# A change to a kernel

A Trainium2 kernel in raw Bass. Each change is traced through the code before it is run; then its result is given, and at the end why.

## The inputs

From the reference program:

~~~python
kernel_name = 'mk_adaln_ffn_d2_seqx_r8_da0e74'
~~~

The reference program's inputs, by name, type and shape:

~~~text
x: float32 [128, 32, 128]
fside_BxS_0: float32 [128, 32]
cond_1024: float32 [128, 128]
L0_ffn_gate_weight: float32 [8, 128]
L0_ffn_gate_bias: float32 [8]
L0_ffn_up_weights: float32 [8, 64, 128]
L0_ffn_down_weights: float32 [8, 128, 64]
L0_ffn_shared_up_weight: float32 [256, 128]
L0_ffn_shared_down_weight: float32 [128, 256]
L1_cond_Wz: float32 [256, 128]
L1_cond_bz: float32 [128]
L1_cond_Wr: float32 [256, 128]
L1_cond_br: float32 [128]
L1_cond_Wh: float32 [256, 128]
L1_cond_bh: float32 [128]
L1_cond_Wp: float32 [128, 128]
L1_cond_bp: float32 [128]
L1_ffn_ln1_w: float32 [128]
L1_ffn_ln1_b: float32 [128]
L1_ffn_w_qkv: float32 [128, 384]
L1_ffn_w_proj: float32 [128, 128]
L1_ffn_ln2_w: float32 [128]
L1_ffn_ln2_b: float32 [128]
L1_ffn_gate_w: float32 [128, 8]
L1_ffn_gate_b: float32 [8]
L1_ffn_w1: float32 [8, 128, 512]
L1_ffn_w2: float32 [8, 512, 128]
~~~

## The kernel

This version passes the check below. Parts that the changes do not touch are left out, as marked.

~~~python
import concourse.bass as bass
from concourse import mybir
from contextlib import ExitStack
F32 = mybir.dt.float32
BF16 = mybir.dt.bfloat16
I32 = mybir.dt.int32
ALU = mybir.AluOpType
ACT = mybir.ActivationFunctionType
AX = mybir.AxisListType
P = 128
B, N, D = 128, 32, 128
T = B * N
G = T // P
BG = P // N
MU, TOL, EPS, ITERS = 0.1, 1e-9, 1e-12, 31
class Memory:
    def __init__(self, nc, ctx):
        self.nc, self.ctx = nc, ctx
    def sb(self, name, shape, dt=F32):
        return self.ctx.enter_context(self.nc.sbuf_tensor(name, shape, dt))
    def ps(self, name, shape, dt=F32):
        return self.ctx.enter_context(self.nc.psum_tensor(name, shape, dt))
    def sem(self, name):
        return self.ctx.enter_context(self.nc.semaphore(name))
class Chain:
    def __init__(self, eng, sem, start=0):
        self.eng, self.sem, self.n = eng, sem, start
    def step(self, ins):
        ins.then_inc(self.sem, 1)
        self.n = self.n + 1
        self.eng.wait_ge(self.sem, self.n)
class Constants:
    def __init__(self, mem):
        self.ident = mem.sb("ident", [P, P])
        self.ones = mem.sb("ones", [P, P])
GROUPS_S = 4
TG = G // GROUPS_S
TI = TG // BG
def sinkhorn(nc, io, consts, K, KT, u_last, v_last, early, late, x_n):
# ... lines 40 to 61 stand in the diff
        den_v = mem.sb("den_v", [P, NG, D])
        den_u = mem.sb("den_u", [P, NG, BG * 33])
        inv_u = mem.sb("inv_u", [P, NG, TG])
        held_u = mem.sb("held_u", [P, NG, TG])
        u_hist = mem.sb("u_hist", [P, (ITERS + 3) * G])
        v_hist = mem.sb("v_hist", [P, (ITERS + 2) * B])
        u_diff = mem.sb("u_diff", [P, G])
        over = mem.sb("over", [P, 2, G])
        still = mem.sb("still", [1, 2, ITERS])
        stop = mem.sb("stop", [1, 1])
        stop_i = mem.sb("stop_i", [1, 1], I32)
        moved = mem.sb("moved", [P, ITERS, NG])
        ps_g = [mem.ps(f"ps_g{k}", [P, 512]) for k in range(NG)]
        ps_v = [t[:, 0:D] for t in ps_g]
# ... lines 76 to 95 stand in the diff
            return v_pad[:, h].rearrange("p c (i w) -> p c i w", w=WIDE)[:, :, :, 0:BG]
# ... lines 97 to 108 stand in the diff
                sp.dma_start(early.wp[:], io["gru_wp"]).then_inc(early.gru_in, 16)
                sp.dma_start(early.bias[:], io["gru_b"]).then_inc(early.gru_in, 16)
                sp.dma_start(early.h_in[:], io["cond_t"]).then_inc(early.gru_in, 16)
                sp.dma_start(early.up[:], io["up0_t"]).then_inc(early.ffn_in, 16)
                sp.dma_start(early.down[:], io["down0_t"].rearrange("(j p) d -> p j d", p=P)).then_inc(early.ffn_in, 16)
                sp.dma_start(x_n[:], io["x_nt"]).then_inc(early.ffn_in, 16)
                sp.dma_start(early.gate_w[:], io["gate_w0_t"]).then_inc(early.gate_in, 16)
                sp.dma_start(early.gate_b[:], io["gate_b0"].broadcast_to([P, 8])).then_inc(early.gate_in, 16)
                sp.dma_start(late.ln1_wb[:], io["ln1_wb"]).then_inc(late.loaded, 16)
                sp.dma_start(late.ln2_wb[:], io["ln2_wb"]).then_inc(late.loaded, 16)
                sp.dma_start(late.gate_w[:], io["gate_w1"]).then_inc(late.loaded, 16)
                sp.dma_start(late.gate_b[:], io["gate_b1"].broadcast_to([P, 8])).then_inc(late.loaded, 16)
                sp.dma_start(late.w_qkv[:].rearrange("p k d -> p (k d)"), io["w_qkv"]).then_inc(late.loaded, 16)
                sp.dma_start(late.w_proj[:, 0:D], io["w_proj"]).then_inc(late.loaded, 16)
            @block.gpsimd
# ... lines 124 to 165 stand in the diff
                    g.tensor_tensor(u_diff[:], u_hist[:, bass.ds(i * TG + G, G)], u_hist[:, bass.ds(i * TG, G)],
                                    ALU.subtract).then_inc(s["diffed"], NG)
                    c = Chain(pool, s["held"], i)
                    for h in range(NG):
                        gs = slice(h * TG, (h + 1) * TG)
                        pool.wait_ge(inv_done, i + h + 1)
                        pool.sem_inc(s["seen"], 1)
                        c.step(g.tensor_scalar(held_u[:, h, :], inv_u[:, h, :], 1.0 / EPS, 0.0, ALU.min, ALU.max))
                        g.tensor_tensor(u_hist[:, bass.ds(i * TG + 2 * G + h * TG, TG)], held_u[:, h, :], r_t[:, gs],
                                        ALU.mult).then_inc(u_kept, 1)
# ... lines 176 to 193 stand in the diff
                    fn(over[:, 1, :], over[:, 0, :], ACT.Relu, bias=neg_tol[:],
                       accum_out=moved[:].rearrange("p t h -> p (t h)")[:, bass.ds(i, 1)]).then_inc(s["judged"], NG)
                    act.wait_ge(s["judged"], i + NG)
# ... lines 197 to 215 stand in the diff
                            t = h * TG + j * TI + i
                            last = mm(ps_v[h][32 * j:32 * j + 32, :], u_pad[:, h, j, 32 * i:32 * i + 32], K[:, t * D:(t + 1) * D],
                                      start=i == 0, stop=i == TI - 1)
                    last.then_inc(v_mm, 1)
                def turn(h):
                    for q in range(4):
                        last = mm(ps_g[h][32 * q:32 * q + 32, 2 * D:2 * D + BW], den_v[:, h, 32 * q:32 * q + 32],
                                  pick[:].rearrange("p c j i -> p (c j i)"), start=True, stop=True)
                    last.then_inc(t_mm, 1)
                def to_rows(h):
                    for i in range(TI):
                        for c in range(BG):
                            b = c * G + h * TG + i * BG
# ... lines 229 to 275 stand in the diff
                for _ in range(14):
                    mm(ps_g[0][:, 0:P], ident[:], ident[:], start=True, stop=True)
            @block.vector
# ... lines 279 to 315 stand in the diff
                    v.reciprocal(diagonal_v(h), ps_t[h]).then_inc(v_ready, 1)
                def turn_back(h, i):
                    dve.wait_ge(u_mm, i + h + 1)
                    v.transpose(den_u[:, h, 0:D], ps_u[h]).then_inc(turned, 1)
                def inverse(h, i):
                    dve.wait_ge(turned, i + h + 1)
                    dve.wait_ge(u_kept, i + h + 1)
                    v.reciprocal(inv_u[:, h, :].rearrange("p (i q) -> p q i", q=BG),
                                 den_u[:, h, :].rearrange("p (q w) -> p q w", w=33)[:, :, 0:TG]
                                 .rearrange("p q (i a) -> p q i a", a=BG)[:, :, :, 0]).then_inc(inv_done, 1)
                def spread(h, i):
# ... lines 327 to 340 stand in the diff
                    turn_back(1, i)
                    spread(0, i)
                    inverse(1, i)
                    turn_back(2, i)
                    spread(1, i)
                    inverse(2, i)
                    spread(2, i)
# ... lines 348 to 357 stand in the diff
                c.step(v.tensor_tensor(still[:, 1, :], still[:, 0, :], rounds[:], ALU.add))
                c.step(v.tensor_reduce(stop[:], still[:, 1, :], AX.X, ALU.min))
                c.step(v.tensor_scalar(stop_i[:], stop[:], float(ITERS), None, ALU.min))
                k = v.value_load(stop_i[0:1, 0:1], min_val=0, max_val=ITERS)
                dve.wait_ge(s["v_kept"], NG * ITERS + NG)
                v.tensor_copy(v_last[:].rearrange("p (c g w) -> p g c w", g=NG, w=TG),
                              v_hist[:, bass.ds(k * B, B)].rearrange("p (g c w) -> p g c w", c=BG, w=TG))
                dve.wait_ge(u_kept, NG * ITERS + NG)
                v.tensor_copy(u_last[:], u_hist[:, bass.ds(k * G + G, G)])
class EarlyWeights:
    def __init__(self, mem):
        self.wx = mem.sb("gru_wx", [P, 3, D])
        self.wh = mem.sb("gru_wh", [P, 3, D])
        self.wp = mem.sb("gru_wp", [P, D])
        self.bias = mem.sb("gru_b", [P, 4])
        self.h_in = mem.sb("h_in", [P, B])
        self.up = mem.sb("up0", [P, 6 * P])
        self.down = mem.sb("down0", [P, 6, D])
# ... lines 376 to 378 left out
        self.gru_in = mem.sem("gru_in")
        self.ffn_in = mem.sem("ffn_in")
        self.gate_in = mem.sem("gate_in")
        self.pref = mem.sem("pref")
class LateWeights:
    COUNT = 6
    def __init__(self, mem):
# ... lines 386 to 395 left out
        self.loaded = mem.sem("late_in")
class Schedule:
    J, JR, STEPS = 6, 4, 4
# ... lines 399 to 402 left out
    LEAD_DOWNS = (0, 1, 6, 7, 2, 3, 4, 5)
    RELUS = 3
    NEXT = 2
    def __init__(self):
        J, STEPS = self.J, self.STEPS
# ... lines 408 to 411 left out
        for t in range(N):
            here = []
# ... lines 414 to 442 left out
        first = [p for p in self.LEAD_DOWNS if not self.shared[p]]
# ... lines 444 to 449 left out
    def count(self, order):
        return {p: k + 1 for k, p in enumerate(order)}
def plan_ffn_gru(nc, io, consts, K, KT, u_last, v_last, pt_n, x_n, x1, ys, early, late, norm, xn_t, setup, tables):
    ident = consts.ident
    E, GE = 8, 4
    CH = 4
    W = 512
# ... lines 457 to 459 left out
    TP = N // PARTS
    Z, R, C = range(3)
    S = Schedule()
    J, JR, STEPS, QS, ORDER = S.J, S.JR, S.STEPS, S.QS, S.ORDER
    SLOTS_H = S.UPS_FIRST
    wx, wh, wp, bias, h_in, up, down = early.wx, early.wh, early.wp, early.bias, early.h_in, early.up, early.down
    gate_w, gate_b, prefer = early.gate_w, early.gate_b, early.prefer
    cw_d = nc.dram_tensor("cw_d", (E, T), F32, kind="Internal").ap()
    with ExitStack() as ctx:
        mem = Memory(nc, ctx)
# ... lines 470 to 502 left out
        LG = st.STEPS
        TAIL = N - LG
# ... lines 505 to 509 left out
        u_turned, u_out, timed, u_mm, pt_ready, l_mm, scored, dve_s, weighed, w_mm, w_first, w_second, w_out, w_back0, w_back1 = (
            mem.sem("p_" + n) for n in ("u_turned", "u_out", "timed", "u_mm", "pt_ready", "l_mm", "scored", "dve", "weighed", "w_mm",
# ... lines 512 to 515 left out
        def held(p):
            k = p % SLOTS_H
            first = SLOTS_H - T // W
# ... lines 519 to 521 left out
        h_mm, y_mm, relu_done, squared, gated, y_read = (
            mem.sem("f_" + n) for n in ("h_mm", "y_mm", "relu_done", "squared", "gated", "y_read"))
        r_mm, r_out, folded_mm = (mem.sem("r_" + n) for n in ("mm", "out", "folded"))
        ps_turn = (ps_h[0], ps_h[1], ps_y[0], ps_y[1])
        gates_mm, c_mm, p_mm, r_done, z_done, c_done, h_done, rh_done, y_done, own = (
            mem.sem("g_" + n) for n in ("gates_mm", "c_mm", "p_mm", "r_done", "z_done", "c_done", "h_done", "rh_done",
                                        "y_done", "own"))
        with nc.Block(no_gpsimd_drain=True) as block:
            @block.sync
            def _(sp):
# ... lines 532 to 545 left out
                for q in range(2, QS):
                    sp.wait_ge(gated, S.last_gate[q - 2])
                    repeat(q)
                    if q == 2:
                        sp.wait_ge(w_second, 4)
                        sp.dma_start(cw_d[:, 4 * W:T], cw_t[:, 4 * W:T]).then_inc(w_out, 16)
                        sp.wait_ge(w_out, 48)
                sp.wait_ge(setup.made, Setup.FILL)
                sp.dma_start(tables.sorted_x.rearrange("(e s) w -> s e w", s=CAP)[0:P],
                             tables.nobody[:, None, :].broadcast_to([P, E_MOE, ROW])).then_inc(tables.filled, 16)
            @block.gpsimd
            def _(pool):
# ... lines 558 to 563 left out
                c.step(g.affine_select(out=block_mask[:], in_=block_mask[:], compare_op=ALU.is_ge, fill=0.0, base=0,
                                       pattern=[[-DK, J4], [-J4 * DK, R4]], channel_multiplier=1))
                c.step(g.affine_select(out=block_mask[:], in_=block_mask[:], compare_op=ALU.is_ge, fill=0.0,
                                       base=DK - 1, pattern=[[DK, J4], [J4 * DK, R4]], channel_multiplier=-1))
                c.step(g.memset(row_mask[:], 1.0))
                c.step(g.affine_select(out=row_mask[:], in_=row_mask[:], compare_op=ALU.is_ge, fill=0.0, base=0,
                                       pattern=[[-N, R4]], channel_multiplier=1))
                c.step(g.affine_select(out=row_mask[:], in_=row_mask[:], compare_op=ALU.is_ge, fill=0.0, base=N - 1,
                                       pattern=[[N, R4]], channel_multiplier=-1))
                g.tensor_copy(vb[:].rearrange("p k b j r e -> p (k b j) r e")[:, :, :, DK],
                              row_mask[:, None, :].broadcast_to([P, 2 * 8 * J4, R4])).then_inc(setup.ones_in, 1)
# ... lines 575 to 582 left out
                c.step(g.affine_select(out=setup.before[:], in_=setup.before[:], compare_op=ALU.is_ge, fill=0.0, base=-1,
                                       pattern=[[1, P]], channel_multiplier=-1))
# ... lines 585 to 607 left out
                for part in range(N // LG):
                    for n in range(part * LG, (part + 1) * LG):
                        keep_step(n)
                    ts = slice(part * LG, (part + 1) * LG)
                    six, gap, total, var = st.six[:, ts, :], st.gap[:, ts], st.total[:, ts], st.var[:, ts]
                    rough, scale, shift = st.rough[:, ts], st.scale[:, ts], st.shift[:, ts]
# ... lines 614 to 635 left out
            def _(pe):
                mm = nc.tensor.matmul
                def spread_u(c):
                    if c >= 2:
                        pe.wait_ge(pt_ready, c - 1)
                    for k in range(STEPS):
                        n = c * STEPS + k
                        last = nc.tensor.transpose(ps_u[c % 2][:, k * B:(k + 1) * B], u_t[:, n:n + 1].broadcast_to([P, P]), ident[:])
                    last.then_inc(u_mm, 1)
                def logits(q):
                    part, first = divmod(q * STEPS, TP)
                    for k in range(STEPS):
                        n = q * STEPS + k
                        last = mm(ps_l[part][:, first + k, :], pt_n[:, n * B:(n + 1) * B], gate_w[:], start=True, stop=True)
                    last.then_inc(l_mm, 1)
                def turn_weights(q):
                    if q >= 4 and q < 7:
                        pe.wait_ge(w_first, q - 3)
                    for k in range(STEPS):
                        last = nc.tensor.transpose(ps_w[q][0:E, k * B:(k + 1) * B], cw[:, q * STEPS + k, :], ident[:])
# ... lines 656 to 686 left out
                for q in range(BG):
                    rows = slice(q * N, (q + 1) * N)
                    last = mm(ps_ut[rows, :], u_last[rows, :], ident[rows, rows], start=True, stop=True)
# ... lines 690 to 729 left out
                def turn_residual(c):
# ... lines 731 to 735 left out
                    for k in range(4):
                        last = nc.tensor.transpose(ps_turn[c % 4][:, k * P:(k + 1) * P],
# ... lines 738 to 743 left out
                def turn_back(pair):
                    pe.wait_ge(st.level, 2 * pair + 2)
                    for k in range(2):
                        last = nc.tensor.transpose(back_at[pair][:, k * B:(k + 1) * B], st.xh[:, (2 * pair + k) % st.SLOTS, :], ident[:])
# ... lines 748 to 789 left out
                def stay_warm(count):
                    for _ in range(count):
                        mm(ps_h[0][:, 0:P], ident[:], ident[:], start=True, stop=True)
# ... lines 793 to 803 left out
            def _(act):
                fn = nc.scalar.activation
# ... lines 806 to 1020 left out
WIDE = D + 8
class FirstNorm:
    STEPS = 4
    SLOTS = 8
# ... lines 1025 to 1032 left out
        self.scale = mem.sb("ln1_scale", [P, N])
# ... lines 1034 to 1047 left out
        self.before = mem.sb("before", [P, P], BF16)
# ... lines 1049 to 1056 left out
        self.eps_in, self.made, self.ones_in, self.carried = (
            mem.sem("t_" + n) for n in ("eps_in", "made", "ones_in", "carried"))
# ... lines 1059 to 1063 left out
TABLE = 32
CAP = P + T
SLOTS = E_MOE * CAP
ROW = 272
RESID, ROOT, SHIFT, TOKEN = WIDE, WIDE + P, WIDE + P + 1, WIDE + P + 2
# ... lines 1069 to 1081 left out
        self.made = mem.sem("tables_made")
# ... lines 1083 to 1088 left out
        self.first = [sum(self.SIZES[:n]) for n in range(len(self.SIZES))]
        self.last = [f + k - 1 for f, k in zip(self.first, self.SIZES)]
def attend_route_experts(nc, io, consts, ys, xn_t, turned_x1, spare, rows, late, setup, tables, sorted_x, w1, w2, w_ready):
    ident, ones = consts.ident, consts.ones
    E = E_MOE
    CB = 8
    NC = B // CB
    GR = CB // BG
    J, R, DK = 4, 4, 8
    DE = DK + 1
# ... lines 1099 to 1103 left out
    PAIR = 2 * S.SIZES[0]
# ... lines 1105 to 1107 left out
    before, every, carry, carry_first, lane = setup.before, setup.every, setup.carry, setup.carry_first, setup.lane
    tile_no, tile_at, places = setup.tile_no, setup.tile_at, setup.places
    made, ones_in, carried = setup.made, setup.ones_in, setup.carried
# ... lines 1111 to 1117 left out
    NEAR = 3
    BATCHES = ((0, 4), (4, 8), (8, EARLY))
# ... lines 1120 to 1122 left out
    with ExitStack() as ctx:
        mem = Memory(nc, ctx)
# ... lines 1125 to 1146 left out
        count = mem.sb("count1", [P, E])
# ... lines 1148 to 1161 left out
        x_t = mem.sb("xT", [P, 2, P])
# ... lines 1163 to 1172 left out
        base = mem.sb("base1", [P, TABLE])
        ps_s = mem.ps("ps_ss", [P, R, 512])
        ps_qk = mem.ps("ps_qk", [P, 2, CT])
        ps_v = mem.ps("ps_vv", [P, 512])
# ... lines 1177 to 1210 left out
        with nc.Block(no_gpsimd_drain=True) as block:
# ... lines 1212 to 1304 left out
            def _(pe):
# ... lines 1306 to 1335 left out
                def turn(c, k):
                    pe.wait_ge(exp_done, c + 1)
                    if past(c, 1):
                        pe.wait_ge(t_out, c * 2)
                    if past(c, 2):
                        pe.wait_ge(x2_done, c - 1)
                    for g, bank in enumerate((ps_t, ps_o)):
                        if g == 1 and not past(c, 1):
                            pe.wait_ge(g_out, 4)
                        if g == 1 and past(c, 1):
                            pe.wait_ge(on_done, c)
                        for j in range(J):
                            last = nc.tensor.transpose(bank[:, j * P:(j + 1) * P],
                                                       prob[:, k, g * J + j].rearrange("p r n -> p (r n)"), ident[:])
                        last.then_inc(t_mm, 1)
                def mix(c, k):
                    pe.wait_ge(t_out, c * 2 + 2)
                    pe.wait_ge(v_out, c + 1)
                    for g in range(GR):
                        for j in range(J):
                            for q in range(BG):
                                at = (g * J + j) * R * DE
                                last = mm(ps_o[32 * q:32 * q + 32, at:at + R * DE], prob_t[:, g, j, q * N:(q + 1) * N],
                                          vb[:, k, g * BG + q, j].rearrange("p r e -> p (r e)"), start=True, stop=True)
                    last.then_inc(o_mm, 1)
                def turn_output(c, k):
# ... lines 1362 to 1366 left out
                    for g in range(GR):
                        last = nc.tensor.transpose(ps_ot[:, g * P:(g + 1) * P], on[:, k, g * P:(g + 1) * P], ident[:])
                    last.then_inc(ot_mm, 1)
                def project_output(c, k):
# ... lines 1371 to 1375 left out
                    for g in range(GR):
                        mm(ps_p[:, g * WIDE:(g + 1) * WIDE], o_t[:, k, g * P:(g + 1) * P], w_proj[:], start=True, stop=False)
                        last = mm(ps_p[:, g * WIDE:(g + 1) * WIDE], ys[:, :, :, GR * c + g], late.turn_gate[:], start=False, stop=True)
                    last.then_inc(p_mm, 1)
                def rank(i):
# ... lines 1381 to 1385 left out
                    for t in range(PAIR):
                        last = mm(ranked[:, t + 1:PAIR + 1, :], every[:], hot[:, t, None, :].broadcast_to([P, PAIR - t, E]),
# ... lines 1388 to 1439 left out
                def up(d):
# ... lines 1441 to 1447 left out
                    for q in range(Q):
                        last = mm(ps_h[d % 2][:, q * P:(q + 1) * P], w1_near[:, d % NEAR, q * P:(q + 1) * P], x_t[:, d % 2, :],
                                  start=True, stop=True)
                    last.then_inc(h_mm, 1)
                def down(d, words):
# ... lines 1453 to 1456 left out
                    for q in range(Q):
                        last = mm(ps_y[d % len(ps_y)][:, 0:D], hid_t[:, d % 2, q, :], w2[:, bass.ds(at + q * D, D)],
# ... lines 1459 to 1487 left out
            def _(act):
                fn = nc.scalar.activation
                act.wait_ge(made, MASKS)
                act.wait_ge(heads, 1)
                def heads_apart(c):
# ... lines 1493 to 1497 left out
                    for j in range(J):
                        last = fn(km[:, :, j, :], bank[:, 1, :].rearrange("p (b n) -> p b n", n=N), ACT.Copy,
                                  scale=head_mask[:, j:j + 1])
# ... lines 1501 to 1504 left out
                def exponential(c):
                    act.wait_ge(sub_done, c + 1)
                    e = prob[:, c % 2].rearrange("p a r n -> p (a r n)")
                    fn(e, e, ACT.Exp, scale=SCALE).then_inc(exp_done, 1)
# ... lines 1509 to 1551 left out
                def level(d):
# ... lines 1553 to 1556 left out
                    fn(xh[:, d % 2, :], xt[:, k, 0:P], ACT.Identity, scale=xt[:, k, ROOT:ROOT + 1],
                       bias=xt[:, k, SHIFT:SHIFT + 1]).then_inc(xh_out, 1)
                def plain(d):
# ... lines 1560 to 1562 left out
                    fn(x_t[:, d % 2, :], ps_x[d % 2][:, 0:P], ACT.Identity, scale=ln2_wb[:, 0:1],
                       bias=ln2_wb[:, 1:2]).then_inc(x_out, 1)
# ... lines 1565 to 1586 left out
            def _(dve):
                v = nc.vector
                tt, ts, stt = v.tensor_tensor, v.tensor_scalar, v.scalar_tensor_tensor
# ... lines 1590 to 1607 left out
                def over_sum(k):
# ... lines 1609 to 1614 left out
                    tt(on[:, k % 2, :].rearrange("p (a d) -> p a d", d=DK), mixed[:, :, 0:DK],
                       inv[:, :, None].broadcast_to([P, A, DK]), ALU.mult).then_inc(on_done, 1)
                def turn_values(k):
                    dve.wait_ge(v_mm, k + 1)
                    if k >= 2:
                        dve.wait_ge(v_out, k - 1)
                    v.transpose(vn[:, k % 2, :], ps_v[:, 0:CT]).then_inc(v_read, 1)
# ... lines 1622 to 1626 left out
                def moments(n):
# ... lines 1628 to 1635 left out
                    tt(var[:, gs], var[:, gs], gap[:, gs], ALU.add).then_inc(summed, 1)
# ... lines 1637 to 1639 left out
                def choose(n):
# ... lines 1641 to 1650 left out
                    tt(hot[:], eq[:, gs, :], top[:, gs, None].broadcast_to(wide), ALU.is_equal).then_inc(hot_done, 1)
                def place(n):
# ... lines 1653 to 1656 left out
                    with nc.allow_low_precision(reason="one nonzero term of each sum"):
                        v.tensor_reduce(tables.slot_i[:, gs], eq[:, gs, :], AX.X, ALU.add).then_inc(slots_done, 1)
                dve.wait_ge(made, MASKS + 1)
# ... lines 1660 to 1679 left out
                dve.wait_ge(made, TABLES)
# ... lines 1681 to 1698 left out
                with nc.allow_low_precision(reason="whole numbers below two to the power of 24"):
                    v.tensor_reduce(tables.early_packed_i[:], digits[:, early].rearrange("p (w k) -> p w k", k=PACK),
                                    AX.X, ALU.add).then_inc(tables.made, 1)
                over_sum(NC - 1)
                def resid_early(n):
                    lo, hi = BATCHES[n]
                    for d in range(lo, hi):
                        dve.wait_ge(loaded[d % SEMS], 16 * (d // SEMS + 1))
                    v.tensor_copy(token_i[:, lo:hi], xt[:, lo:hi, TOKEN]).then_inc(r_out, 1)
                    tt(xt[:, lo:hi, RESID:RESID + D], xt[:, lo:hi, 0:D], xt[:, lo:hi, RESID:RESID + D], ALU.add).then_inc(r_out, 1)
# ... lines 1709 to 1775 left out
                with nc.allow_low_precision(reason="whole numbers below two to the power of 24"):
                    v.tensor_reduce(tables.packed_i[:], digits[:].rearrange("p (w k) -> p w k", k=PACK),
                                    AX.X, ALU.add).then_inc(tables.made, 1)
# ... lines 1779 to 1782 left out
                dve.wait_ge(tables.made, 2)
# ... lines 1784 to 1797 left out
def adaln_ffn(nc, io):
    with ExitStack() as ctx:
# ... lines 1800 to 1804 left out
        buf_d = keep.sb("buf_d", [P, T])
        u_last = keep.sb("u_last", [P, G])
        v_last = keep.sb("v_last", [P, B])
        early, late = EarlyWeights(keep), LateWeights(keep)
        sorted_x = nc.dram_tensor("sorted_x", (SLOTS, ROW), F32, kind="Internal").ap()
        w_ready = keep.sem("w_ready")
        consts = Constants(keep)
        sinkhorn(nc, io, consts, buf_a, buf_b, u_last, v_last, early, late, buf_d)
        ys = buf_a[:].rearrange("p (g q n) -> p q n g", q=BG, n=N)
        x1 = buf_x1[:].rearrange("p (q n g) -> p q n g", q=BG, n=N)
        w1, w2 = buf_x1, buf_b
        tables = Tables(keep, sorted_x)
        with ExitStack() as until:
            setup = Setup(Memory(nc, until))
            xn_t = Memory(nc, until).sb("xn_t", [P, T])[:].rearrange("p (b n) -> p b n", n=N)
            with ExitStack() as first:
                norm = FirstNorm(Memory(nc, first))
                plan_ffn_gru(nc, io, consts, buf_a, buf_b, u_last, v_last, buf_c, buf_d, x1, ys, early, late, norm, xn_t, setup, tables)
            rows = Memory(nc, until).sb("rows", [P, N, ROW])
            attend_route_experts(nc, io, consts, ys, xn_t, buf_d, buf_c, rows, late, setup, tables, sorted_x, w1, w2, w_ready)
def kernel(**inputs):
    import numpy as np
    import concourse.bacc as bacc
    from concourse.bass_utils import run_bass_kernel_spmd as run
    a = {k: np.asarray(v) for k, v in inputs.items()}
    flat = np.ascontiguousarray
    order = [q * (B // BG) + g for g in range(B // BG) for q in range(BG)]
# ... lines 1832 to 1839 stand in the diff
        "gate_w0_t": a["L0_ffn_gate_weight"].T,
        "gate_b0": a["L0_ffn_gate_bias"].reshape(1, -1),
        "up0_t": np.concatenate([a["L0_ffn_up_weights"].reshape(-1, D), a["L0_ffn_shared_up_weight"]]).T,
        "down0_t": np.concatenate([a["L0_ffn_down_weights"].transpose(0, 2, 1).reshape(-1, D),
                                   a["L0_ffn_shared_down_weight"].T]),
        "gru_wx": np.concatenate([w[:D] for w in (wz, wr, wh)]),
        "gru_wh": np.concatenate([w[D:] for w in (wz, wr, wh)]),
        "gru_wp": a["L1_cond_Wp"],
        "gru_b": np.stack([a[f"L1_cond_b{k}"] for k in "zrhp"], 1),
        "ln1_wb": np.stack([a["L1_ffn_ln1_w"], a["L1_ffn_ln1_b"]], 1),
        "ln2_wb": np.stack([a["L1_ffn_ln2_w"], a["L1_ffn_ln2_b"]], 1),
        "w_qkv": a["L1_ffn_w_qkv"],
        "w_proj": a["L1_ffn_w_proj"].reshape(4, 4, 8, D).transpose(1, 0, 2, 3).reshape(D, D),
        "gate_w1": a["L1_ffn_gate_w"],
        "gate_b1": a["L1_ffn_gate_b"].reshape(1, -1),
        "w1": a["L1_ffn_w1"].transpose(1, 0, 2).reshape(P, -1),
        "w2": a["L1_ffn_w2"].reshape(E_MOE, HID // P, P, D).transpose(2, 0, 1, 3).reshape(P, -1),
    }
    laid = {"in_" + k: flat(v) for k, v in laid.items()}
    nc = bacc.Bacc("TRN2", target_bir_lowering=False, num_devices=1)
    io = {k[3:]: nc.dram_tensor(k, v.shape, F32, kind="ExternalInput").ap() for k, v in laid.items()}
    io["out"] = nc.dram_tensor("out", (B, N, D), F32, kind="ExternalOutput").ap()
    adaln_ffn(nc, io)
    return run(nc, [laid], core_ids=[0]).results[0]["out"]
~~~

## The check

Each version is built for the chip and then run in the instruction-level simulator with its race detector on. The run must end, and the outputs must be finite and agree with the reference within bounds. A version can fail by a data race, a semaphore race, a deadlock, NaN or inf, wrong values, a read of memory that it has not written, or a refusal by the build. The simulator fills memory that was never written with NaN and refuses most reads of bytes that still belong to an earlier tile. The race detector takes semaphore waits and drains, with what follows from them, as order. Queue order serves between TensorE's matmuls and transposes, except in the row-tile case below; on another engine it does not order a compute instruction's write after an earlier compute instruction's read, whatever the distance. It also counts as data races, when nothing orders them, two engines on one PSUM bank and 32-partition quadrant, reads included; two matmuls from different row tiles of one tiling mode into one bank and quadrant; and two Pool instructions in which different Q7 cores both read or both write the same 16 partitions, the cores being counted from each operand's start partition. A wait on an engine's compute instruction covers its earlier compute instructions. Most reads of SBUF or PSUM bytes last written under another tensor's name are refused, padding included.

## Change 1, to the kernel above

~~~diff
--- before.py
+++ after.py
@@ -40,22 +40,22 @@
     ident, ones = consts.ident, consts.ones
     NG, W, BW = GROUPS_S, T // GROUPS_S, TG * BG
     WIDE = 36
+    HT, KBANKS = TG // 2, 3
+    HALVES = G // HT
+    ABOVE = TI * BG
+    IDENT, OWN, PADDED, SIDED, READY = 2, 5, 8, 13, 21
     with ExitStack() as ctx:
         mem = Memory(nc, ctx)
-        same_batch = mem.sb("same_batch", [P, P])
         own_batch = mem.sb("own_batch", [P, BG])
-        first_row = mem.sb("first_row", [P, BG])
         neg_tol = mem.sb("neg_tol", [P, 1])
-        floor = mem.sb("floor", [P, 1])
+        side = mem.sb("side", [P, 1])
+        floor = mem.sb("floor", [P, NG])
+        ones_pad = mem.sb("ones_pad", [P, TI * WIDE])
         rounds = mem.sb("rounds", [1, ITERS])
         pick = mem.sb("pick", [P, BG, BG, TI])
         c_t = mem.sb("c_t", [P, B])
         r_t = mem.sb("r_t", [P, G])
-        ksum = mem.sb("ksum", [P, G])
-        kinv = mem.sb("kinv", [P, G])
-        own_sum = mem.sb("own_sum", [P, G])
-        kinv_row = mem.sb("kinv_row", [P, BG, G])
-        r_own = mem.sb("r_own", [P, G, BG])
+        ksum = mem.sb("ksum", [P, NG])
         r_blk = mem.sb("r_blk", [P, G, BG])
         u_pad = mem.sb("u_pad", [P, NG, BG, TI * WIDE])
         v_pad = mem.sb("v_pad", [P, NG, BG, TI * WIDE])
@@ -76,20 +76,13 @@
         ps_u = [t[:, D:2 * D] for t in ps_g]
         ps_t = [t[:, 2 * D:2 * D + BW].rearrange("p (c i q) -> p c i q", c=BG, q=BG) for t in ps_g]
         ps_s = mem.ps("ps_sum", [P, 512])
-        s = {n: mem.sem("s_" + n) for n in ("made", "clear", "x_in0", "x_in1", "x_in2", "x_in3", "x_in4", "xt_in0", "xt_in1",
-                                            "xt_in2", "xt_in3", "cr_in", "k_exp", "kt_exp", "ksums", "kinv_out",
-                                            "sums_mm", "kinv_mm", "kt_scaled", "kt_pooled", "dve", "diffed", "u_read",
-                                            "judged", "overs", "v_kept", "held", "seen", "kdone")}
+        ps_k = [mem.ps(f"ps_k{k}", [P, HT * P]) for k in range(KBANKS)]
+        s = {n: mem.sem("s_" + n) for n in ("made", "clear", "r_in", "c_in", "k_exp", "k_mm", "kt_done", "sums_mm", "summed",
+                                            "floors", "diffed", "u_read", "judged", "overs", "v_kept", "held", "seen", "kdone")}
         v_mm, v_den, t_mm, v_ready, u_mm, turned, inv_done, u_kept = (
             mem.sem("s_" + n) for n in ("v_mm", "v_den", "t_mm", "v_ready", "u_mm", "turned", "inv_done", "u_kept"))
         u_ready = [mem.sem(f"s_u_ready{h}") for h in range(NG)]
-        x_in = [s[f"x_in{c}"] for c in range(NG + 1)]
-        parts = [(h * TG, (h + 1) * TG) for h in range(NG - 1)] + [(G - TG, G - TG // 2), (G - TG // 2, G)]
-        xt_in = [s[f"xt_in{c}"] for c in range(NG)]
-        xv = io["x"].rearrange("(g p) m -> p g m", p=P)
-        Kv = K[:].rearrange("p (g m) -> p g m", m=D)
-        def of_group(t, h):
-            return t.rearrange("p (c g w) -> p c g w", c=BG, g=NG)[:, :, h, :]
+        x_in = [mem.sem(f"s_x_in{k}") for k in range(HALVES)]
         def diagonal_u(h):
             return u_pad[:, h].rearrange("p j (i w) -> p (j i) w", w=WIDE)[:, :, 0:BG]
         def diagonal_v(h):
@@ -97,12 +90,14 @@
         with nc.Block(no_gpsimd_drain=True) as block:
             @block.sync
             def _(sp):
-                for k, (lo, hi) in enumerate(parts):
-                    sp.dma_start(Kv[:, lo:hi, :], xv[:, lo:hi, :]).then_inc(x_in[k], 16)
-                sp.dma_start(r_t[:], io["r_t"]).then_inc(s["cr_in"], 16)
-                sp.dma_start(c_t[:], io["cond_t"]).then_inc(s["cr_in"], 16)
-                for h in range(NG):
-                    sp.dma_start(of_group(KT[:], h), of_group(io["x_t"], h)).then_inc(xt_in[h], 16)
+                def load(k):
+                    cols = slice(k * HT * D, (k + 1) * HT * D)
+                    sp.dma_start(K[:, cols], io["x"][:, cols]).then_inc(x_in[k], 16)
+                load(0)
+                sp.dma_start(r_t[:], io["r_t"]).then_inc(s["r_in"], 16)
+                sp.dma_start(c_t[:], io["cond_t"]).then_inc(s["c_in"], 16)
+                for k in range(1, HALVES):
+                    load(k)
                 sp.wait_ge(u_mm, 2 * NG)
                 sp.dma_start(early.wx[:], io["gru_wx"].rearrange("(g p) d -> p g d", p=P)).then_inc(early.gru_in, 16)
                 sp.dma_start(early.wh[:], io["gru_wh"].rearrange("(g p) d -> p g d", p=P)).then_inc(early.gru_in, 16)
@@ -124,42 +119,35 @@
             def _(pool):
                 g = nc.gpsimd
                 c = Chain(pool, s["made"])
-                for t, width in ((same_batch, N), (own_batch, 1)):
-                    v = t[:].rearrange("p (b n) -> p b n", n=width)
-                    c.step(g.memset(t[:], 1.0))
-                    c.step(g.affine_select(out=v, in_=v, compare_op=ALU.is_ge, fill=0.0, base=0,
-                                           pattern=[[-N, BG], [0, width]], channel_multiplier=1))
-                    c.step(g.affine_select(out=v, in_=v, compare_op=ALU.is_ge, fill=0.0, base=N - 1,
-                                           pattern=[[N, BG], [0, width]], channel_multiplier=-1))
-                c.step(g.memset(first_row[:], 0.0))
-                c.step(g.affine_select(out=first_row[:], in_=first_row[:], compare_op=ALU.not_equal, fill=1.0, base=0,
-                                       pattern=[[-N, BG]], channel_multiplier=1))
-                c.step(g.memset(ones[:], 1.0))
+                c.step(g.memset(ident[:], 0.0))
+                c.step(g.affine_select(out=ident[:], in_=ident[:], compare_op=ALU.not_equal, fill=1.0,
+                                       base=0, pattern=[[-1, P]], channel_multiplier=1))
+                v = own_batch[:].rearrange("p (b n) -> p b n", n=1)
+                c.step(g.memset(own_batch[:], 1.0))
+                c.step(g.affine_select(out=v, in_=v, compare_op=ALU.is_ge, fill=0.0, base=0,
+                                       pattern=[[-N, BG], [0, 1]], channel_multiplier=1))
+                c.step(g.affine_select(out=v, in_=v, compare_op=ALU.is_ge, fill=0.0, base=N - 1,
+                                       pattern=[[N, BG], [0, 1]], channel_multiplier=-1))
+                c.step(g.memset(ones_pad[:], 0.0))
+                for lo in (0, ABOVE):
+                    c.step(g.tensor_copy(ones_pad[:].rearrange("p (i w) -> p i w", w=WIDE)[:, :, lo:lo + BG],
+                                         own_batch[:, None, :].broadcast_to([P, TI, BG])))
+                c.step(g.memset(side[:], EPS))
+                for q in range(BG):
+                    c.step(g.memset(side[32 * q:32 * q + ABOVE, :], -EPS))
                 c.step(g.memset(pick[:], 0.0))
-                c.step(g.affine_select(out=pick[:], in_=pick[:], compare_op=ALU.not_equal, fill=1.0, base=0,
-                                       pattern=[[-1, BG], [-32, BG], [-BG, TI]], channel_multiplier=1))
-                c.step(g.affine_select(out=pick[:], in_=pick[:], compare_op=ALU.not_equal, fill=1.0, base=1 - P,
-                                       pattern=[[0, BG], [0, BG], [0, TI]], channel_multiplier=1))
-                c.step(g.memset(floor[:], -EPS))
-                c.step(g.affine_select(out=floor[:], in_=floor[:], compare_op=ALU.not_equal, fill=EPS, base=1 - P,
-                                       pattern=[[0, 1]], channel_multiplier=1))
+                for base in (0, -ABOVE):
+                    c.step(g.affine_select(out=pick[:], in_=pick[:], compare_op=ALU.not_equal, fill=1.0, base=base,
+                                           pattern=[[-1, BG], [-32, BG], [-BG, TI]], channel_multiplier=1))
                 c.step(g.memset(u_hist[:, 0:G], 1.0))
                 c.step(g.memset(v_hist[:, 0:P], 0.0))
                 c.step(g.memset(neg_tol[:], -TOL))
                 c.step(g.iota(rounds[:], pattern=[[1, ITERS]], base=0, channel_multiplier=0,
                               allow_small_or_imprecise_dtypes=True))
-                c.step(g.memset(ident[:], 0.0))
-                c.step(g.affine_select(out=ident[:], in_=ident[:], compare_op=ALU.not_equal, fill=1.0,
-                                       base=0, pattern=[[-1, P]], channel_multiplier=1))
+                c.step(g.memset(ones[:], 1.0))
                 g.iota(early.prefer[:], pattern=[[-1, 8]], base=8, channel_multiplier=0,
                        allow_small_or_imprecise_dtypes=True).then_inc(early.pref, 1)
                 pool.sem_inc(s["u_read"], NG)
-                pool.wait_ge(s["kinv_out"], 2)
-                for h in (1, 3):
-                    pool.wait_ge(s["kt_exp"], h + 1)
-                    here = of_group(KT[:], h).rearrange("p c (w n) -> p c w n", n=N)
-                    g.tensor_tensor(here, here, of_group(c_t[:], h)[:, :, :, None].broadcast_to([P, BG, TG, N]),
-                                    ALU.mult).then_inc(s["kt_pooled"], 1)
                 with nc.gpsimd.Fori(0, NG * ITERS, NG) as i:
                     pool.wait_ge(u_kept, i + NG)
                     pool.wait_ge(s["u_read"], i + NG)
@@ -176,18 +164,14 @@
             @block.scalar
             def _(act):
                 fn = nc.scalar.activation
-                for k, (lo, hi) in enumerate(parts):
+                def exponential(k):
                     act.wait_ge(x_in[k], 16)
-                    fn(K[:, lo * D:hi * D], K[:, lo * D:hi * D], ACT.Exp, scale=-1.0 / MU).then_inc(s["k_exp"], 1)
-                for h in range(NG):
-                    act.wait_ge(xt_in[h], 16)
-                    fn(of_group(KT[:], h), of_group(KT[:], h), ACT.Exp, scale=-1.0 / MU).then_inc(s["kt_exp"], 1)
-                act.wait_ge(s["made"], 17)
-                act.sem_inc(s["v_kept"], NG)
-                with nc.scalar.Fori(0, NG * ITERS, NG) as i:
-                    for h in range(NG):
-                        act.wait_ge(v_mm, i + h + 1)
-                        fn(den_v[:, h, :], ps_v[h], ACT.Relu, bias=floor[:]).then_inc(v_den, 1)
+                    cols = slice(k * HT * D, (k + 1) * HT * D)
+                    fn(K[:, cols], K[:, cols], ACT.Exp, scale=-1.0 / MU).then_inc(s["k_exp"], 1)
+                def clamp(h, i):
+                    act.wait_ge(v_mm, i + h + 1)
+                    fn(den_v[:, h, :], ps_v[h], ACT.Relu, bias=floor[:, h:h + 1]).then_inc(v_den, 1)
+                def judge_and_keep(i):
                     act.wait_ge(s["diffed"], i + NG)
                     fn(over[:, 0, :], u_diff[:], ACT.Abs).then_inc(s["u_read"], NG)
                     act.wait_ge(s["u_read"], i + 2 * NG)
@@ -197,19 +181,45 @@
                     act.wait_ge(v_ready, i + NG)
                     nc.scalar.copy(v_hist[:, bass.ds(i * (B // NG) + B, B)].rearrange("p (h i q) -> p h i q", i=TI, q=BG),
                                    v_pad[:].rearrange("p g c (i w) -> p (g c) i w", w=WIDE)[:, :, :, 0:BG]).then_inc(s["v_kept"], NG)
+                for k in range(HALVES - 2):
+                    exponential(k)
+                act.wait_ge(s["floors"], 1)
+                clamp(0, 0)
+                exponential(HALVES - 2)
+                exponential(HALVES - 1)
+                for h in range(1, NG):
+                    act.wait_ge(s["floors"], h + 1)
+                    clamp(h, 0)
+                act.wait_ge(s["made"], READY)
+                act.sem_inc(s["v_kept"], NG)
+                judge_and_keep(0)
+                with nc.scalar.Fori(NG, NG * ITERS, NG) as i:
+                    for h in range(NG):
+                        clamp(h, i)
+                    judge_and_keep(i)
             @block.tensor
             def _(pe):
                 mm = nc.tensor.matmul
-                pe.wait_ge(s["made"], 17)
-                def stay_warm(count):
-                    for _ in range(count):
-                        mm(ps_g[3][:, 0:P], ident[:], ident[:], start=True, stop=True)
-                pe.wait_ge(s["made"], 20)
-                pe.wait_ge(s["k_exp"], 2)
-                stay_warm(10)
-                pe.wait_ge(s["ksums"], NG + 1)
-                mm(ps_s[:, 0:G], same_batch[:], ksum[:], start=True, stop=True).then_inc(s["sums_mm"], 1)
-                stay_warm(4)
+                pe.wait_ge(s["made"], IDENT)
+                for _ in range(8):
+                    mm(ps_g[3][:, 0:P], ident[:], ident[:], start=True, stop=True)
+                def transposed(k):
+                    pe.wait_ge(s["k_exp"], k + 1)
+                    if k >= KBANKS:
+                        pe.wait_ge(s["kt_done"], k - KBANKS + 1)
+                    for n in range(HT):
+                        t = k * HT + n
+                        last = nc.tensor.transpose(ps_k[k % KBANKS][:, n * P:(n + 1) * P], K[:, t * D:(t + 1) * D], ident[:])
+                    last.then_inc(s["k_mm"], 1)
+                def sums(h):
+                    if h >= 1:
+                        pe.wait_ge(s["summed"], h)
+                    for i in range(TI):
+                        for j in range(BG):
+                            t = h * TG + j * TI + i
+                            last = mm(ps_s[32 * j:32 * j + 32, 0:D], ones_pad[:, 32 * i:32 * i + 32], K[:, t * D:(t + 1) * D],
+                                      start=i == 0, stop=i == TI - 1)
+                    last.then_inc(s["sums_mm"], 1)
                 def to_columns(h):
                     for i in range(TI):
                         for j in range(BG):
@@ -229,47 +239,53 @@
                             last = mm(ps_u[h][32 * c:32 * c + 32, :], v_pad[:, h, c, 32 * i:32 * i + 32], KT[:, b * N:(b + BG) * N],
                                       start=i == 0, stop=i == TI - 1)
                     last.then_inc(u_mm, 1)
-                def one_round(i, first):
-                    pe.wait_ge(u_ready[0], i + 1)
-                    to_columns(0)
-                    if first:
-                        pe.wait_ge(s["kinv_out"], 1)
-                        mm(ps_s[:, G:G + B], ones[:], kinv_row[:].rearrange("p c t -> p (c t)"),
-                           start=True, stop=True).then_inc(s["kinv_mm"], 1)
-                    pe.wait_ge(u_ready[1], i + 1)
-                    to_columns(1)
-                    pe.wait_ge(u_ready[2], i + 1)
-                    to_columns(2)
+                def one_round(i):
+                    for h in range(NG - 1):
+                        pe.wait_ge(u_ready[h], i + 1)
+                        to_columns(h)
                     pe.wait_ge(v_den, i + 1)
                     turn(0)
+                    pe.wait_ge(v_den, i + 2)
+                    turn(1)
                     pe.wait_ge(u_ready[3], i + 1)
                     to_columns(3)
-                    pe.wait_ge(v_den, i + 2)
-                    turn(1)
                     pe.wait_ge(v_den, i + 3)
                     turn(2)
                     pe.wait_ge(v_ready, i + 1)
-                    if first:
-                        pe.wait_ge(s["kt_scaled"], 1)
                     to_rows(0)
                     pe.wait_ge(v_den, i + 4)
                     turn(3)
-                    pe.wait_ge(v_ready, i + 2)
-                    if first:
-                        pe.wait_ge(s["kt_pooled"], 1)
-                    to_rows(1)
-                    pe.wait_ge(v_ready, i + 3)
-                    if first:
-                        pe.wait_ge(s["kt_scaled"], 2)
-                    to_rows(2)
-                    pe.wait_ge(v_ready, i + 4)
-                    if first:
-                        pe.wait_ge(s["kt_pooled"], 2)
-                    to_rows(3)
-                one_round(0, True)
+                    for h in range(1, NG):
+                        pe.wait_ge(v_ready, i + h + 1)
+                        to_rows(h)
+                pe.wait_ge(s["made"], PADDED)
+                for h in range(NG):
+                    transposed(2 * h)
+                    transposed(2 * h + 1)
+                    sums(h)
+                    if h == NG - 1:
+                        pe.wait_ge(v_den, 2)
+                        turn(1)
+                    pe.wait_ge(u_ready[h], 1)
+                    to_columns(h)
+                    if h == NG - 2:
+                        pe.wait_ge(s["made"], READY)
+                        pe.wait_ge(v_den, 1)
+                        turn(0)
+                pe.wait_ge(v_ready, 1)
+                to_rows(0)
+                pe.wait_ge(v_den, 3)
+                turn(2)
+                pe.wait_ge(v_ready, 2)
+                to_rows(1)
+                pe.wait_ge(v_den, 4)
+                turn(3)
+                for h in range(2, NG):
+                    pe.wait_ge(v_ready, h + 1)
+                    to_rows(h)
                 with nc.tensor.Fori(NG, NG * ITERS, 2 * NG) as i:
-                    one_round(i, False)
-                    one_round(i + NG, False)
+                    one_round(i)
+                    one_round(i + NG)
                 pe.wait_ge(s["judged"], NG * ITERS)
                 mm(ps_s[0:1, 0:ITERS], ones[:, 0:1], moved[:, :, 0], start=True, stop=True).then_inc(s["overs"], 1)
                 pe.wait_ge(u_ready[0], NG * (ITERS + 1))
@@ -279,37 +295,32 @@
             def _(dve):
                 v = nc.vector
                 tt = v.tensor_tensor
-                c = Chain(dve, s["dve"])
                 v.memset(u_pad[:], 0.0).then_inc(s["clear"], 1)
                 v.memset(v_pad[:], 0.0).then_inc(s["clear"], 1)
-                for n, (lo, hi) in enumerate(parts):
-                    dve.wait_ge(s["k_exp"], n + 1)
-                    v.tensor_reduce(ksum[:, lo:hi], Kv[:, lo:hi, :], AX.X, ALU.add).then_inc(s["ksums"], 1)
-                dve.wait_ge(s["made"], 17)
-                dve.wait_ge(s["cr_in"], 32)
+                dve.wait_ge(s["made"], OWN)
                 dve.wait_ge(s["clear"], 2)
-                c.step(tt(r_own[:], r_t[:, :, None].broadcast_to([P, G, BG]), own_batch[:, None, :].broadcast_to([P, G, BG]), ALU.mult))
-                dve.wait_ge(s["sums_mm"], 1)
-                c.step(v.tensor_scalar(own_sum[:], ps_s[:, 0:G], EPS, None, ALU.max))
-                c.step(v.reciprocal(kinv[:], own_sum[:]))
-                def first_u(h):
+                dve.wait_ge(s["r_in"], 16)
+                for h in range(NG):
                     here = slice(h * TG, (h + 1) * TG)
-                    tt(diagonal_u(h), r_own[:, here, :], kinv[:, here, None].broadcast_to([P, TG, BG]), ALU.mult).then_inc(u_ready[h], NG)
-                first_u(0)
-                tt(kinv_row[:], kinv[:, None, :].broadcast_to([P, BG, G]), first_row[:, :, None].broadcast_to([P, BG, G]),
-                   ALU.mult).then_inc(s["kinv_out"], 1)
-                for h in range(1, NG):
-                    first_u(h)
-                c.step(tt(r_blk[:], r_own[:], kinv[:, :, None].broadcast_to([P, G, BG]), ALU.mult))
+                    tt(diagonal_u(h), r_t[:, here, None].broadcast_to([P, TG, BG]),
+                       own_batch[:, None, :].broadcast_to([P, TG, BG]), ALU.mult).then_inc(u_ready[h], NG)
+                tt(r_blk[:], r_t[:, :, None].broadcast_to([P, G, BG]), own_batch[:, None, :].broadcast_to([P, G, BG]),
+                   ALU.mult).then_inc(s["clear"], 1)
                 v.tensor_copy(u_hist[:, G:2 * G], r_t[:]).then_inc(u_kept, NG)
-                dve.wait_ge(s["kinv_mm"], 1)
-                tt(c_t[:], c_t[:], ps_s[:, G:G + B], ALU.mult).then_inc(s["kinv_out"], 1)
-                dve.wait_ge(s["kinv_out"], 2)
-                dve.wait_ge(u_kept, NG)
-                def scale_by_c(h):
-                    dve.wait_ge(s["kt_exp"], h + 1)
-                    here = of_group(KT[:], h).rearrange("p c (w n) -> p c w n", n=N)
-                    tt(here, here, of_group(c_t[:], h)[:, :, :, None].broadcast_to([P, BG, TG, N]), ALU.mult).then_inc(s["kt_scaled"], 1)
+                dve.wait_ge(s["c_in"], 16)
+                dve.wait_ge(s["made"], SIDED)
+                def scaled(k):
+                    ts = slice(k * HT, (k + 1) * HT)
+                    dve.wait_ge(s["k_mm"], k + 1)
+                    tt(KT[:].rearrange("p (q t n) -> p q t n", q=BG, n=N)[:, :, ts, :],
+                       ps_k[k % KBANKS][:].rearrange("p (t q n) -> p q t n", q=BG, n=N),
+                       c_t[:].rearrange("p (q t) -> p q t", q=BG)[:, :, ts, None].broadcast_to([P, BG, HT, N]),
+                       ALU.mult).then_inc(s["kt_done"], 1)
+                def lowest(h):
+                    dve.wait_ge(s["sums_mm"], h + 1)
+                    v.tensor_reduce(ksum[:, h:h + 1], ps_s[:, 0:D], AX.X, ALU.add).then_inc(s["summed"], 1)
+                    dve.wait_ge(s["summed"], h + 1)
+                    v.tensor_scalar(floor[:, h:h + 1], ksum[:, h:h + 1], EPS, side[:, 0:1], ALU.max, ALU.mult).then_inc(s["floors"], 1)
                 def invert(h, i):
                     dve.wait_ge(t_mm, i + h + 1)
                     dve.wait_ge(s["v_kept"], i + NG)
@@ -327,14 +338,12 @@
                     dve.wait_ge(inv_done, i + h + 1)
                     v.scalar_tensor_tensor(out=diagonal_u(h), in0=inv_u[:, h, :, None].broadcast_to([P, TG, BG]), scalar=1.0 / EPS,
                                            in1=r_blk[:, h * TG:(h + 1) * TG, :], op0=ALU.min, op1=ALU.mult).then_inc(u_ready[h], NG)
-                def one_round(i, first):
-                    if first:
-                        scale_by_c(0)
+                def one_round(i):
                     invert(0, i)
                     invert(1, i)
-                    if first:
-                        scale_by_c(2)
                     invert(2, i)
+                    finish(i)
+                def finish(i):
                     turn_back(0, i)
                     invert(3, i)
                     inverse(0, i)
@@ -348,10 +357,18 @@
                     turn_back(3, i)
                     inverse(3, i)
                     spread(3, i)
-                one_round(0, True)
+                for h in range(NG):
+                    scaled(2 * h)
+                    scaled(2 * h + 1)
+                    lowest(h)
+                    if h >= NG - 2:
+                        invert(h - NG + 2, 0)
+                dve.wait_ge(s["clear"], 3)
+                invert(2, 0)
+                finish(0)
                 with nc.vector.Fori(NG, NG * ITERS, 2 * NG) as i:
-                    one_round(i, False)
-                    one_round(i + NG, False)
+                    one_round(i)
+                    one_round(i + NG)
                 c = Chain(dve, s["kdone"])
                 dve.wait_ge(s["overs"], 1)
                 c.step(v.tensor_scalar(still[:, 0, :], ps_s[0:1, 0:ITERS], 0.0, float(2 * ITERS), ALU.is_gt, ALU.mult))
@@ -1832,8 +1849,7 @@
     xs = a["x"][order].reshape(T, D)
     wz, wr, wh = (a[f"L1_cond_W{k}"] for k in "zrh")
     laid = {
-        "x": xs,
-        "x_t": a["x"].reshape(T, D).T,
+        "x": xs.reshape(G, P, D).transpose(1, 0, 2).reshape(P, -1),
         "x_nt": a["x"].transpose(2, 1, 0).reshape(D, T),
         "cond_t": a["cond_1024"].T,
         "r_t": a["fside_BxS_0"][order].reshape(G, P).T,
~~~

### Trace

Step 1. The hunks, in order.
- Names: HT=4, HALVES=8, KBANKS=3, ABOVE=8, and `made` thresholds 2/5/8/13/21. `side`, `floor` [P,4], `ones_pad` [P,72] and `ksum` [P,4] come in; the kinv buffers go.
- PSUM and semaphores: three `ps_k` banks; `floors`, `summed`, `kt_done` and `k_mm` are new, and `x_in` goes from five to eight.
- Sync: eight loads of K with r_t and c_t between them; no x_t load.
- Pool: new constant order; its share of the KT scaling goes.
- Scalar: `clamp` and `judge_and_keep`; round 0 is peeled, and `act.sem_inc(s["v_kept"], NG)` moves.
- Tensor: transposes of K, `sums`, a peeled round 0.
- Vector: `scaled`, `lowest`, and a peeled round 0 with `invert` inside the h loop.
- Host: x is laid out as [P, G*D]; x_t goes.

Step 2. Does the `made` count match its constants? ident takes 1 and 2. own_batch takes 3 to 5. ones_pad's memset is 6 and its copies are 7 and 8. side takes 9, then 10 to 13. pick takes 14 to 16, u_hist 17, v_hist 18, neg_tol 19, rounds 20, ones 21. IDENT 2, OWN 5, PADDED 8, SIDED 13 and READY 21 all agree.

Step 3. PSUM space: four `ps_g`, one `ps_s` and three `ps_k` of [128, 512] fp32 make 8 banks of 2 KiB. The Trainium skill's PSUM page gives 8 banks per partition, so they fit exactly. SBUF shrinks.

Step 4. Is the floor arithmetic right? With width 36, window i=0 of `ones_pad` puts own_batch at columns 0-3 and 8-11, and window i=1 at 4-7 and 12-15. So `ps_s` rows 32j+4i+q hold batch sums, repeated 8 rows up. `side` is -EPS on rows 0-7 of each quadrant and EPS elsewhere. `clamp` therefore yields relu(den - S*EPS) below and S*EPS above, and `pick` with bases 0 and -8 adds the two. That is max(den, S*EPS), so v carries 1/S where KT and u_pad carried kinv before. The algebra agrees.

Step 5. Is KT in the right column order? Tile t, row q*32+n is batch q*32+t by `order`. `scaled` writes "(q t n)" from ps_k "(t q n)", so column (q*32+t)*32+n receives it. `to_rows` reads b = c*G + h*TG + i*BG, which matches. In `scaled` only in0 is in PSUM, which VectorE allows.

Step 6. PSUM reuse in the prologue. `transposed(3)` reuses bank 0 after `kt_done` >= 1, that is after scaled(0); `transposed(7)` waits for 5, scaled(4). `sums(h)` waits for `summed` >= h. `turn(0)` writes bank ps_g[0] after `v_den` >= 1, when clamp(0) has read it. Each sum group starts once per quadrant j, and i=1 accumulates in that quadrant. These accesses are ordered.

Step 7. Is `r_blk` ready before `spread`? It increments `clear` to 3, and `dve.wait_ge(s["clear"], 3)` stands before `finish(0)`. The removed wait on `u_kept` is replaced by the ones in `inverse`; Pool adds to `u_kept` only after it has reached 4.

Step 8. Now the waits of the peeled round, on DVE. The loop runs scaled(0), scaled(1), lowest(0); scaled(2), scaled(3), lowest(1); scaled(4), scaled(5), lowest(2). At h=2 the test `if h >= NG - 2` holds, so `invert(0, 0)` comes next. Its printed lines are `dve.wait_ge(t_mm, i + h + 1)`, that is 1, and `dve.wait_ge(s["v_kept"], i + NG)`, that is 4. Only after it come scaled(6), scaled(7), lowest(3) and invert(1, 0).

Step 9. Can t_mm reach 1? PE after to_columns(2) waits for made 21 and v_den 1, then runs turn(0). clamp(0, 0) needs v_mm 1 and floors 1, both earlier. So t_mm reaches 1, and this wait closes.

Step 10. Can v_kept reach 4? Its increments are `act.sem_inc(s["v_kept"], NG)` and the copy at the end of `judge_and_keep`, both on ACT. The Pool code increments u_read, held, seen, u_kept and diffed, not v_kept. On ACT the order is exponential(0..5), floors >= 1, clamp(0,0), exponential(6), exponential(7), then for h = 1, 2, 3 `act.wait_ge(s["floors"], h + 1)` and clamp(h, 0), then made 21, and only then the sem_inc.

Step 11. At h=3 ACT waits for floors >= 4. `floors` is incremented only in `lowest`, once per h, so the fourth comes from lowest(3). On DVE lowest(3) stands behind invert(0, 0), which waits for v_kept >= 4. ACT gives v_kept its 4 only after floors reaches 4. The two engines wait on each other.

Step 12. Could a different interleaving break the cycle? DVE stops with floors = 3, summed = 3, kt_done = 6, v_kept = 0. ACT finishes clamp(1) and clamp(2) and stops with floors = 3 against 4. PE runs transposed(6) and (7), sums(3), turn(1) after v_den 2, and to_columns(3), then stops at v_ready >= 1. Pool stops at inv_done >= 1. Each engine's stream is in order at these waits, so lowest(3) cannot overtake invert(0, 0). In the earlier version the sem_inc stood before ACT's loop and depended on `made` alone; there no such cycle existed.

Step 13. Remaining places. The Sync load of early weights waits for u_mm 8, never reached here. The history, judging and final copy lines keep their counts, as far as the printed lines show; plan_ffn_gru's use of KT is left out.

Step 14. Weighing. No race, refusal or unwritten read is found before the stop. The cycle of v_kept and floors is certain on every schedule and comes in round 0, before any output exists. The forecast is a deadlock between ACT and DVE.

Verdict before the run: it deadlocks (chance of passing: 2 in 100).

### Result

The version deadlocked.

~~~text
DeadlockException: Deadlock detected!
simulate(): machine quiescent with 45 timeline(s) still parked — deadlock:
  core 0 I-156: parked on SemWait { wait: SyncWait { sync_type: semaphore, id: 130, ant_name: Some("s_inv_done"), wait_mode: sem_ge_reg, wait_value: None, wait_reg: Some("Pool_tmp_153") }, receive_overhead_ns: 8 }
  core 0 I-233: parked on SemWait { wait: SyncWait { sync_type: semaphore, id: 115, ant_name: Some("s_floors"), wait_mode: sem_ge_imm, wait_value: Some(4), wait_reg: None }, receive_overhead_ns: 4 }
  core 0 I-428: parked on SemWait { wait: SyncWait { sync_type: semaphore, id: 127, ant_name: Some("s_v_ready"), wait_mode: sem_ge_imm, wait_value: Some(1), wait_reg: None }, receive_overhead_ns: 29 }
[cut]
~~~

## Trying a fix

Step 11 found it: I-233 is ACT's `s_floors` wait for 4, which lowest(3) must supply; I-156 (Pool) and I-428 (PE, `s_v_ready` 1) starve behind invert(0, 0). The message is cut before any DVE line. The opening `v_kept` credit must precede ACT's `floors` waits.

~~~diff
--- before.py
+++ after.py
@@ -182,4 +182,5 @@
                     nc.scalar.copy(v_hist[:, bass.ds(i * (B // NG) + B, B)].rearrange("p (h i q) -> p h i q", i=TI, q=BG),
                                    v_pad[:].rearrange("p g c (i w) -> p (g c) i w", w=WIDE)[:, :, :, 0:BG]).then_inc(s["v_kept"], NG)
+                act.sem_inc(s["v_kept"], NG)
                 for k in range(HALVES - 2):
                     exponential(k)
@@ -192,5 +193,4 @@
                     clamp(h, 0)
                 act.wait_ge(s["made"], READY)
-                act.sem_inc(s["v_kept"], NG)
                 judge_and_keep(0)
                 with nc.scalar.Fori(NG, NG * ITERS, NG) as i:
~~~

invert(0, 0) then needs only `t_mm` 1, so lowest(3) brings `floors` to 4. No v_hist copy precedes round 0's inversions, so the credit guards nothing there; judge_and_keep(0) still follows made 21, which orders the v_hist and neg_tol fills. Counts stay equal. `v_kept` reaches 8 only after `v_ready` 4, hence after DVE's first waits. The risk left is a value or race fault beyond the old stop, mostly in left-out code. Chance of passing: 88 in 100.

The patched version passed the check.

The run confirms that the moved credit ends the deadlock and that outputs, races and counts pass with change 1 otherwise whole; the patched version was not run on a chip. The patch cures the fault, adds no wait and gives up nothing of the change. "The opening `v_kept` credit must precede ACT's `floors` waits" is too strong: only the wait for 4 needs `lowest(3)`; those for 1 to 3 are met before `invert(0, 0)`.

## Why change 1 failed

A credit that opens a wait must not depend on work queued behind that wait. This rule comes from the code's counts. In the original kernel the `sem_inc` stood behind loads, exponentials and `made` only, none of which waits on DVE. A chip would hang too (not run): the Trainium skill's page on debugging hangs names unsatisfiable semaphore waits as a cause.

The trace in hindsight. Steps 8, 10 and 11 decided it, and the run of the patched version bears them out.

One phrase is false, in step 12: the earlier increment "depended on `made` alone". It also stood behind `act.wait_ge(x_in[k], 16)` and `act.wait_ge(xt_in[h], 16)`; those are loads, so the conclusion that no such cycle existed holds.

The patched version, which differs from the failing one only by the moved increment, bears out steps 3 to 7 as far as the check goes, and answers what step 13 left open about lines not printed.

To carry over. When a first round is peeled and interleaved with a prologue, list for each initial credit (`sem_inc`) every wait now ahead of it on its engine, and check that none needs an instruction queued behind the credit's own consumer.
